# A change to a kernel

A Trainium2 kernel in raw Bass for eight cores. Each change is traced through the code before it is run; then its result is given, and at the end why.

## The inputs

From the reference program:

~~~python
kernel_name = 'mk_prb_d1_jaxref_1024_de68ec'
def setup_inputs(seed: int = 0):
    np.random.seed(seed)
    _w = jnp.asarray
    def _L0_attn_setup():
        import jax, jax.numpy as jnp
        import numpy as np
        DIM = 1024
        EPS = 1e-12
        def _rmsnorm(x, gamma):
            norm = jnp.sqrt(jnp.sum(x * x, axis=-1, keepdims=True))
            scale = jnp.asarray(np.sqrt(x.shape[-1]), x.dtype)
            return x / jnp.maximum(norm, EPS) * scale * gamma
        key = jax.random.key(seed)
        k1, k2, k3 = jax.random.split(key, 3)
        b, n, d = (2, 4096, DIM)
        x = jax.random.normal(k1, (b, n, d), dtype=jnp.float32)
        w_qkva = jax.random.normal(k2, (3 * d, d), dtype=jnp.float32) * (1.0 / np.sqrt(d))
        gamma = jnp.ones((d,), dtype=jnp.float32)
        return {'x': x, 'gamma': gamma, 'w_qkva': w_qkva}
    _L0_attn_in = _L0_attn_setup()
    def _L0_ffn_setup():
        import jax, jax.numpy as jnp
        import numpy as np
        LN_EPS = 1e-05
        def layernorm(x, g, b):
            mu = jnp.mean(x, axis=-1, keepdims=True)
            var = jnp.mean((x - mu) ** 2, axis=-1, keepdims=True)
            return (x - mu) * jax.lax.rsqrt(var + LN_EPS) * g + b
        def act_quant_fake(x):
            scale = 127.0 / jnp.clip(jnp.max(jnp.abs(x), axis=-1, keepdims=True), 1e-05)
            return jnp.clip(jnp.round(x * scale), -128.0, 127.0) / scale
        def weight_quant_fake(w):
            scale = 1.0 / jnp.clip(jnp.mean(jnp.abs(w)), 1e-05)
            return jnp.clip(jnp.round(w * scale), -1.0, 1.0) / scale
        def bitlinear(x, w, b):
            dqx = act_quant_fake(x)
            dqw = weight_quant_fake(w)
            return jnp.einsum('btd,hd->bth', dqx, dqw) + b
        key = jax.random.key(seed)
        ks = jax.random.split(key, 5)
        B, T, D, H = (8, 4096, 1024, 4096)
        return {'x': jax.random.normal(ks[0], (B, T, D), dtype=jnp.float32), 'ln1_g': jnp.ones((D,), jnp.float32), 'ln1_b': jnp.zeros((D,), jnp.float32), 'w1': jax.random.normal(ks[1], (H, D), dtype=jnp.float32) * (1.0 / np.sqrt(D)), 'b1': jax.random.normal(ks[2], (H,), dtype=jnp.float32) * 0.02, 'ln2_g': jnp.ones((H,), jnp.float32), 'ln2_b': jnp.zeros((H,), jnp.float32), 'w2': jax.random.normal(ks[3], (D, H), dtype=jnp.float32) * (1.0 / np.sqrt(H)), 'b2': jax.random.normal(ks[4], (D,), jnp.float32) * 0.02}
    _L0_ffn_in = _L0_ffn_setup()
    _d = {
        "L0_attn_x": _L0_attn_in["x"],
        "L0_attn_gamma": _L0_attn_in["gamma"],
        "L0_attn_w_qkva": _L0_attn_in["w_qkva"],
        "L0_ffn_ln1_g": _L0_ffn_in["ln1_g"],
        "L0_ffn_ln1_b": _L0_ffn_in["ln1_b"],
        "L0_ffn_w1": _L0_ffn_in["w1"],
        "L0_ffn_b1": _L0_ffn_in["b1"],
        "L0_ffn_ln2_g": _L0_ffn_in["ln2_g"],
        "L0_ffn_ln2_b": _L0_ffn_in["ln2_b"],
        "L0_ffn_w2": _L0_ffn_in["w2"],
        "L0_ffn_b2": _L0_ffn_in["b2"],
    }
    _x0 = _d["L0_attn_x"]
    _d["L0_attn_x"] = jax.random.normal(jax.random.fold_in(jax.random.key(seed), 1), (8, 4096, 1024), dtype=_x0.dtype)
    del _x0
    return _d
~~~

## The kernel

This version passes the check below. Parts that the changes do not touch are left out, as marked.

~~~python
import ml_dtypes
import numpy as np
from contextlib import ExitStack
import concourse.bass as bass
import concourse.mybir as mybir
from concourse.mybir import AluOpType as A, ActivationFunctionType as ACT
from concourse.bass_utils import run_bass_kernel_spmd
F32 = mybir.dt.float32
BF16 = mybir.dt.bfloat16
FP16 = mybir.dt.float16
FP8 = mybir.dt.float8e4
I32 = mybir.dt.int32
# ... lines 13 to 15 left out
D = 1024
H = 4096
NG = 8
NTL = 32
NSLOT = 64
# ... lines 21 to 50 left out
        return 7 + j * 13 // 32
    if j < 96:
        return 22 + (j - 32) * 24 // 64
    return 48 + (j - 96) * 15 // 32
# ... lines 55 to 64 stand in the diff
    return n if n < 4 else (n - 4) % 3
WQ_DVE = (0, 1, 3, 4, 6, 7, 9, 10, 12, 15, 16, 18, 21, 22)
WQ_ACT = (2, 5, 8, 11, 13, 14, 17, 19, 20, 23)
def build_program():
    nc = bass.Bass("TRN2", target_bir_lowering=False)
    x_h = nc.dram_tensor("x", [SEQ, D], F32, kind="ExternalInput").ap()
    wq_h = nc.dram_tensor("wq", [NWQ, 128, D], F32, kind="ExternalInput").ap()
    w1_h = nc.dram_tensor("w1", [32, 128, D], F32, kind="ExternalInput").ap()
    w2_h = nc.dram_tensor("w2", [32, 128, D], F32, kind="ExternalInput").ap()
    gam_h = nc.dram_tensor("gamma", [128, 8], F32, kind="ExternalInput").ap()
    b2_h = nc.dram_tensor("b2", [128, 8], F32, kind="ExternalInput").ap()
    g1_h = nc.dram_tensor("ln1g", [128, D], F32, kind="ExternalInput").ap()
# ... lines 77 to 84 left out
    with ExitStack() as outer:
        SEM = lambda name: outer.enter_context(nc.semaphore(name))
        SB = lambda *aa: outer.enter_context(nc.sbuf_tensor(*aa))
# ... lines 88 to 98 left out
        s_mmq = SEM("s_mmq")
# ... lines 100 to 108 left out
        s_wsgn = SEM("s_wsgn")
# ... lines 110 to 119 left out
        s_gel = SEM("s_gel")
        s_sq = SEM("s_sq")
        s_h1f = SEM("s_h1f")
# ... lines 123 to 125 left out
        s_d2 = SEM("s_d2")
        s_r2 = SEM("s_r2")
        s_q2 = SEM("s_q2")
        s_qt = [SEM(f"s_qt{c}") for c in range(4)]
        s_m2 = SEM("s_m2")
        s_t1 = SEM("s_t1")
        s_t2 = SEM("s_t2")
        s_t3 = SEM("s_t3")
        s_t4 = SEM("s_t4")
        s_sum = SEM("s_sum")
        s_ab = SEM("s_ab")
        s_bc = SEM("s_bc")
        s_be = SEM("s_be")
        s_ea = SEM("s_ea")
        s_eb = SEM("s_eb")
        s_of11 = SEM("s_of11")
        s_of12 = SEM("s_of12")
        s_of21 = SEM("s_of21")
        s_of22 = SEM("s_of22")
        s_acc11 = SEM("s_acc11")
        s_acc12 = SEM("s_acc12")
        s_acc21 = SEM("s_acc21")
        s_acc22 = SEM("s_acc22")
# ... lines 149 to 151 left out
        s_xo = [SEM(f"s_xo{r}") for r in range(4)]
        s_g2l = SEM("s_g2l")
# ... lines 154 to 156 left out
        W2T = W2F[:, :, :].bitcast(FP8).rearrange("p a (b e) -> p (a b) e", e=D)
        XB = SB("xb", [128, 3, D], F32)
        EAB = SB("eab", [128, D], F32)
# ... lines 160 to 169 left out
        SW = SB("sw", [128, 4], F32)
# ... lines 171 to 177 left out
        TA = SB("ta", [128, 16], F32)
# ... lines 179 to 183 left out
        ST_D2 = SB("st_d2", [128, 4], F32)
# ... lines 185 to 189 left out
        def ln1_scales(v, n):
            x_ready(v, n)
            if n >= 1:
                v.wait_ge(s_r1, 2 * n)
            else:
                v.wait_ge(s_wsgn, 46)
            v.scalar_tensor_tensor(U1[:, :], XS[x_slot(n)], ST_MU[:, n:n + 1], G1[:, :],
                                   A.subtract, A.mult).then_inc(s_l1x, 1)
            v.drain()
            v.scalar_tensor_tensor(U1[:, :], U1[:, :], ST_E[:, n:n + 1], BL1[:, :], A.mult, A.add)
            v.drain()
            v.reduce_max(TL[:, 0:1], U1[:, :], axis=AX, apply_absolute_value=True)
            v.drain()
            v.tensor_scalar(ST_M1[:, n:n + 1], TL[:, 0:1], 1e-5, 1.0 / 127.0, A.max, A.mult)
            v.drain()
            v.reciprocal(ST_S1[:, n:n + 1], ST_M1[:, n:n + 1])
            v.drain().then_inc(s_vd, 1)
# ... lines 207 to 211 left out
        def act_r1(sc, n):
            r = n % 2
            sc.wait_ge(s_vd, n + 1)
            if n >= 2:
                sc.wait_ge(s_xf[r], 16 * (n // 2))
            else:
                sc.wait_ge(s_tr, 31 + n)
            sc.activation(Q1H[:, r, :], U1[:, :], ACT.Identity, bias=CST[:, 2:3],
                          scale=ST_S1[:, n:n + 1]).then_inc(s_r1, 1)
            sc.activation(QX1[:, r, 1024:1152:32], ST_S1[:, n:n + 1].to_broadcast([128, 4]), ACT.Copy,
                          scale=SW[:, 0:1]).then_inc(s_r1, 1)
            sc.activation(ST_D1[:, n:n + 1], ST_M1[:, n:n + 1], ACT.Copy, scale=SW[:, 1:2]).then_inc(s_d1, 1)
# ... lines 224 to 229 left out
        with ExitStack() as stA:
            S = lambda *aa: stA.enter_context(nc.sbuf_tensor(*aa))
            WST = S("wst", [128, 4, D], F32)
            WQT = S("wqt", [128, NWQ, 8, 128], BF16)
# ... lines 234 to 240 left out
            GAM = S("gam", [128, 8], F32)
# ... lines 242 to 254 left out
            PS = [stA.enter_context(nc.psum_tensor(f"pa{b}", [128, 512], F32)) for b in range(6)]
# ... lines 256 to 259 left out
            def a_gpsimd(g):
                def wait_wq(K):
                    if K in WQ_DVE:
                        g.wait_ge(s_wqd, WQ_DVE.index(K) + 1)
                    else:
                        g.wait_ge(s_wqa, WQ_ACT.index(K) + 1)
# ... lines 266 to 279 left out
                def load_a(a):
                    if a < 8:
                        g.wait_ge(s_wsgn, a + 1)
# ... lines 283 to 287 left out
                for i in range(16):
                    load_a(8 + i)
                    g.wait_ge(s_wsgn, 8 + i + 1)
# ... lines 291 to 293 left out
                for m in range(24):
                    if m < 12:
                        g.wait_ge(s_wsgn, 32 + m + 1)
                    else:
                        g.wait_ge(s_wsgn, 32 + m + 4 + 1)
                    load_w(w2_h, m, m if m < 8 else m % 4)
                    if m == 17:
                        g.wait_ge(s_mmq, NSLOT - 8)
                        g.dma_start(G2[:, :], g2_h[:, :]).then_inc(s_g2l, 16)
# ... lines 303 to 307 left out
            def a_sync(sync):
                def load_x(m):
                    sync.dma_start(XS[m % 4], rows(x_h, m % NTL)).then_inc(s_xh[m % 4], 16)
# ... lines 311 to 334 left out
            def a_vector(v):
# ... lines 336 to 384 left out
                def norm(m):
# ... lines 386 to 389 left out
                    v.tensor_scalar(QX1[:, m % 2, 0:1024], XS[m % 4], CA[:, c:c + 1], CB[:, c:c + 1],
                                    A.mult, A.add).then_inc(s_xr, 1)
                def wq_item(K):
                    b = K % 16
                    v.wait_ge(s_wl[b], 16 * (K // 16 + 1))
                    v.tensor_tensor(
                        WQT[:, K, :, :], buf[b].rearrange("p (c e) -> p c e", c=8),
                        GAM[:, :].unsqueeze(2).to_broadcast([128, 8, 128]), A.mult).then_inc(s_wqd, 1)
                def round_item(j):
                    kind, w, c, b, loads, o = job(j)
                    v.wait_ge(s_wl[b], 16 * loads)
                    v.tensor_scalar(buf[b], buf[b], SW[:, 2 * w:2 * w + 1], MAGIC, A.mult, A.add).then_inc(s_wrnd, 1)
# ... lines 402 to 404 left out
                def mean_scale(w):
                    v.wait_ge(s_mean, w + 1)
                    v.tensor_scalar(SW[:, 2 * w + 1:2 * w + 2], PM[:, w:w + 1], 1.0 / (4096.0 * 1024.0), 1e-5,
                                    A.mult, A.max).then_inc(s_msc, 1)
# ... lines 409 to 420 left out
                for s in range(NSLOT):
# ... lines 422 to 433 left out
                    v.tensor_tensor_scan(KS[:, s % 2, :], AF[:, s % 2, :], PS[3 * (s % 2) + 1][:, :],
                                         STATE[:, j:j + 1], A.mult, A.add).then_inc(s_scan, 1)
                    v.drain()
                    v.wait_ge(s_mmq, s + 1)
                    v.tensor_tensor(AF[:, s % 2, :], PS[3 * (s % 2) + 2][:, :], KS[:, s % 2, :],
                                    A.mult).then_inc(s_mul, 1)
# ... lines 440 to 479 left out
            def a_scalar(sc):
# ... lines 481 to 496 left out
                def wq_act(K):
                    b = K % 16
                    sc.wait_ge(s_wl[b], 16 * (K // 16 + 1))
                    for c in range(8):
                        a = sc.activation(WQT[:, K, c, :], buf[b][:, 128 * c:128 * (c + 1)], ACT.Copy,
                                          scale=GAM[:, c:c + 1])
# ... lines 503 to 509 left out
                def sign_item(j):
# ... lines 511 to 516 left out
                    sc.activation(dst, buf[b], ACT.Sign, bias=CST[:, 1:2], saturate=False).then_inc(s_wsgn, 1)
# ... lines 518 to 554 left out
            def a_tensor(t):
# ... lines 556 to 567 left out
                for s in range(NSLOT):
# ... lines 569 to 587 left out
                    for q in range(3):
                        if i == 0:
                            if 3 * j + q in WQ_DVE:
                                t.wait_ge(s_wqd, WQ_DVE.index(3 * j + q) + 1)
                            else:
                                t.wait_ge(s_wqa, WQ_ACT.index(3 * j + q) + 1)
# ... lines 594 to 598 left out
                        for c in range(8):
                            mm = t.matmul(PS[3 * (s % 2) + q][:, :], WQT[:, 3 * j + q, c, :],
                                          XRF[:, i % 2, c, :], start=(c == 0), stop=(c == 7))
                        mm.then_inc((s_mma, s_mmk, s_mmq)[q], 1)
                        for m in turn.get(q, ()):
                            xr_t(m)
# ... lines 605 to 619 stand in the diff
            EB = EAB[:, 512:1024]
            B11 = W2T[:, 0:KW, 0:512]
            B12 = W2T[:, 0:KW, 512:1024]
            B21 = W2T[:, KW:2 * KW, 0:512]
            B22 = W2T[:, KW:2 * KW, 512:1024]
            T1 = W2X[:, 0, :, :]
            T2 = W2X[:, 1, :, :]
            T3 = B12
            T4 = W2X[:, 2, :, :]
            A11 = QX2F[:, 0, 0:KW, :]
            A12 = QX2F[:, 0, KW:2 * KW, :]
            A21 = QX2F[:, 1, 0:KW, :]
            A22 = QX2F[:, 1, KW:2 * KW, :]
# ... lines 633 to 639 stand in the diff
            def b_gpsimd(g):
                def stored(n):
                    s = x_slot(n)
                    g.wait_ge(s_xo[s], 16 if n < 4 else 16 * ((n - 4) // 3 + 2))
                def add_store(n):
# ... lines 645 to 650 left out
                    g.tensor_tensor(XS[s], XS[s], ATL[:, :], A.add).then_inc(s_add, 1)
                    g.wait_ge(s_add, n + 1)
                    g.dma_start(rows(out_h, n), XS[s]).then_inc(s_xo[s], 16)
                def next_x(n):
                    s = x_slot(n)
                    stored(n - 3 if n >= 7 else n - 4)
                    g.dma_start(XS[s], rows(x_h, n)).then_inc(s_xl[s], 16)
                def rsd(n):
                    r = n % 2
                    g.wait_ge(s_var, n + 1)
                    g.tensor_tensor(RSD[:, r:r + 1], VAR[:, r:r + 1], EXPO[:, :], A.pow).then_inc(s_pow, 1)
                def accumulate(n, half, ready, src, done):
                    P = n // 2
# ... lines 664 to 717 stand in the diff
                        accumulate(2 * P, 1, s_of12, EA, s_acc12)
                        if b + 5 < NTL:
                            next_x(b + 5)
                    else:
                        accumulate(2 * P, 0, s_of11, OF[:, :], s_acc11)
                        accumulate(2 * P, 1, s_of12, EA, s_acc12)
                    accumulate(2 * P + 1, 0, s_of21, OF[:, :], s_acc21)
                    accumulate(2 * P + 1, 1, s_of22, EB, s_acc22)
                g.wait_ge(s_acc11, 16 * NP)
                g.wait_ge(s_acc12, 16 * NP)
                g.wait_ge(s_acc21, 16 * NP)
                g.wait_ge(s_acc22, 16 * NP)
            def b_sync(sync):
# ... lines 731 to 734 left out
                def sp_qx2(n):
                    P, t = divmod(n, 2)
                    for c in range(4):
                        sync.wait_ge(s_q2, 4 * n + c + 1)
# ... lines 739 to 744 stand in the diff
                            QX2F[:, t, 8 * c:8 * (c + 1), :],
                            QX2O[:, 1024 * c:1024 * (c + 1)]).then_inc(s_qt[c], 16)
                for r in range(2):
                    sync.wait_ge(s_ats[r], 16 * NG)
# ... lines 749 to 753 left out
                sync.wait_ge(s_wsgn, 64)
# ... lines 755 to 765 left out
            def b_vector(v):
                def head(n):
                    r = n % 2
                    v.wait_ge(s_sq, 4 * (n + 1))
                    v.tensor_reduce(TA[:, 0:2], GT[:, r, :, :], axis=AX, op=A.add)
                    v.drain()
                    v.tensor_scalar(TA[:, 2:4], TA[:, 0:2], 1.0 / 4096.0, None, A.mult)
                    v.drain()
                    v.scalar_tensor_tensor(TA[:, 4:5], TA[:, 2:3], TA[:, 2:3], TA[:, 3:4], A.mult, A.subtract,
                                           reverse1=True)
# ... lines 776 to 782 stand in the diff
                            v.wait_ge(s_ats[h], 16 * NG)
                    for c in range(4):
# ... lines 785 to 792 stand in the diff
                    v.tensor_scalar(TA[:, 5:6], VAR[:, r:r + 1], 0.5, None, A.mult)
                    v.drain()
                    v.wait_ge(s_pow, n + 1)
                    v.scalar_tensor_tensor(TA[:, 6:7], RSD[:, r:r + 1], TA[:, 5:6], RSD[:, r:r + 1], A.mult, A.mult)
                    v.drain()
                    v.scalar_tensor_tensor(TA[:, 9:10], TA[:, 6:7], 1.5, RSD[:, r:r + 1], A.subtract, A.mult,
# ... lines 799 to 802 left out
                    v.scalar_tensor_tensor(U2[:, :], U2[:, :], TA[:, 9:10], BL2[:, :], A.mult, A.add).then_inc(s_p2, 1)
                    v.drain()
                def scales(n):
                    r = n % 2
                    v.reduce_max(TA[:, 11:12], U2[:, :], axis=AX, apply_absolute_value=True)
                    v.drain()
                    if n >= 2:
                        v.wait_ge(s_d2, n - 1)
                    v.tensor_scalar(ST_M2[:, r:r + 1], TA[:, 11:12], 1e-5, 1.0 / 127.0, A.max, A.mult)
                    v.drain()
                    v.reciprocal(ST_S2[:, r:r + 1], ST_M2[:, r:r + 1])
                    v.drain().then_inc(s_vsc, 1)
                def quant2(n):
                    for c in range(4):
# ... lines 817 to 854 stand in the diff
                head(0)
# ... lines 856 to 862 stand in the diff
                affine(1)
                scales(1)
                ln1_scales(v, 4)
                quant2(1)
# ... lines 867 to 907 stand in the diff
                    g = 4 * n + c
                    P, i = divmod(g, 8)
                    u = 2 * ((base(P) + i // 2) % 2) + i % 2
# ... lines 911 to 919 stand in the diff
                    o = 4 * n + c
# ... lines 921 to 927 stand in the diff
                    square(n, c)
                def round2(n, c):
                    r = n % 2
                    sc.wait_ge(s_vsc, n + 1)
                    if n >= 1:
                        sc.wait_ge(s_qt[c], 16 * n)
                    if c == 1:
                        if n >= 4:
                            sc.wait_ge(s_of12, n // 2 - 1)
                            sc.wait_ge(s_of22, n // 2 - 1)
                        sc.activation(ST_D2[:, n % 4:n % 4 + 1], ST_M2[:, r:r + 1], ACT.Copy,
                                      scale=SW[:, 3:4]).then_inc(s_d2, 1)
                    sc.activation(QX2O[:, 1024 * c:1024 * (c + 1)], U2[:, 1024 * c:1024 * (c + 1)], ACT.Identity,
                                  bias=CST[:, 2:3], scale=ST_S2[:, r:r + 1]).then_inc(s_r2, 1)
                def seed_b(P):
                    a, b, c, e = banks(P)
                    sc.wait_ge(s_m2, m2(P, 1))
                    sc.activation(b, a, ACT.Copy).then_inc(s_ab, 1)
                def keep_e(P):
                    a, b, c, e = banks(P)
# ... lines 948 to 958 stand in the diff
                    a, b, c, e = banks(P)
                    sc.wait_ge(s_m2, m2(P, 6))
                    sc.activation(c, b, ACT.Copy).then_inc(s_bc, 1)
                def seed_e(P):
                    a, b, c, e = banks(P)
                    sc.wait_ge(s_m2, m2(P, 7))
                    sc.activation(e, b, ACT.Copy).then_inc(s_be, 1)
                def out11(P):
                    a, b, c, e = banks(P)
                    n = 2 * P
                    sc.wait_ge(s_m2, m2(P, 2))
                    sc.wait_ge(s_d2, n + 1)
# ... lines 971 to 976 stand in the diff
                    sc.wait_ge(s_m2, m2(P, 4))
                    sc.wait_ge(s_acc11, 16 * (P + 1))
                    sc.activation(OF[:, :], b, ACT.Copy, scale=ST_D2[:, n % 4 + 1:n % 4 + 2]).then_inc(s_of21, 1)
                sc.wait_ge(s_mmq, NSLOT)
                sc.wait_ge(s_atb, NSLOT)
                first(0, 0)
                gelu(0, 1)
                act_r1(sc, 2)
                square(0, 1)
                first(0, 2)
                act_r1(sc, 3)
                first(0, 3)
                for c in range(4):
                    first(1, c)
                first(2, 0)
                for c in range(4):
                    round2(0, c)
                first(2, 1)
                first(2, 2)
                first(2, 3)
                first(3, 0)
                round2(1, 0)
                round2(1, 1)
# ... lines 1000 to 1052 stand in the diff
                    for r in range(2):
                        t.wait_ge(s_xf[r], 16 * (P + 1))
                        for q in range(4):
                            i = 4 * r + q
                            u = 2 * ((base(P) + i // 2) % 2) + i % 2
                            if i == 0:
                                if P == 0:
                                    t.wait_ge(s_wsgn, 32)
                                    t.wait_ge(s_g1l, 16 * 6)
                                    t.wait_ge(s_sig, NSLOT)
                                    t.wait_ge(s_scan, NSLOT - 1)
                                    t.wait_ge(s_mul, NSLOT - 1)
                                else:
                                    t.wait_ge(s_gel, 6 if P == 1 else 8 * P)
                            if i == 2:
                                if P == 0:
                                    t.wait_ge(s_scan, NSLOT)
                                    t.wait_ge(s_mul, NSLOT)
                                    t.wait_ge(s_xe, NTL)
                                elif P == 1:
                                    t.wait_ge(s_gel, 8)
                                else:
                                    t.wait_ge(s_of11, P - 1)
                                    t.wait_ge(s_of12, P - 1)
                                    t.wait_ge(s_of21, P - 1)
                                    t.wait_ge(s_of22, P - 1)
                            if i == 4 or i == 6:
                                t.wait_ge(s_gel, 8 * P + i - 2)
                            if q % 2 == 0:
                                o = [PP[u + h // 2][:, 512 * (h % 2):512 * (h % 2 + 1)] for h in range(4)]
                                for h in range(4):
                                    w = 512 * (q // 2)
                                    t.matmul(o[h], XF1[32 * h:32 * h + 1, r, 8, :], B1R[32 * h:32 * h + 1, w:w + 512],
                                             start=True, stop=False)
                            for h in range(2):
                                for k in range(8):
                                    mm = t.matmul(o[2 * (q % 2) + h], XF1H[:, r, k, :],
                                                  W1T[:, k, 1024 * q + 512 * h:1024 * q + 512 * (h + 1)],
                                                  start=False, stop=(k == 7))
                            mm.then_inc(s_m1, 1)
                def product(out, x, w, fresh, last):
                    for k in range(KW):
                        mm = t.matmul(out, x[:, k, :], w[:, k, :], start=(fresh and k == 0),
                                      stop=(last and k == KW - 1), skip_group_check=not fresh)
                    return mm
                def direct(out, r, half):
                    for k in range(2 * KW, 32):
                        mm = t.matmul(out, QX2F[:, r, k, :], W2T[:, k, 512 * half:512 * (half + 1)],
                                      start=False, stop=(k == 31), skip_group_check=True)
# ... lines 1102 to 1153 stand in the diff
                first(1)
                for P in range(NP):
                    second(P)
                    if P + 2 < NP:
                        first(P + 2)
# ... lines 1159 to 1206 left out
~~~

## The check

Each version is built for the chip and then run in the instruction-level simulator with its race detector on. The run must end, and the outputs must be finite and agree with the reference within bounds. A version can fail by a data race, a semaphore race, a deadlock, NaN or inf, wrong values, a read of memory that it has not written, or a refusal by the build. The simulator fills memory that was never written with NaN and refuses most reads of bytes that still belong to an earlier tile. The race detector takes semaphore waits and drains, with what follows from them, as order. Queue order serves between TensorE's matmuls and transposes, except in the row-tile case below; on another engine it does not order a compute instruction's write after an earlier compute instruction's read, whatever the distance. It also counts as data races, when nothing orders them, two engines on one PSUM bank and 32-partition quadrant, reads included; two matmuls from different row tiles of one tiling mode into one bank and quadrant; and two Pool instructions in which different Q7 cores both read or both write the same 16 partitions, the cores being counted from each operand's start partition. A wait on an engine's compute instruction covers its earlier compute instructions. Most reads of SBUF or PSUM bytes last written under another tensor's name are refused, padding included.

## Change 1, to the kernel above

~~~diff
--- before.py
+++ after.py
@@ -55,10 +55,15 @@
 SUM_SLOT = (20, 46)
 NP = NTL // 2
 KW = 12
+ND = 3
+LATE = 6
+AHEAD = (3, 2, 2, 2, 2, 2)
 STEPS = (1, 5, 6, 2, 7, 3, 4, 8)
 STEPS_END = (1, 2, 5, 6, 7, 3, 4, 8)
+def steps(P):
+    return (2, 3, 4, 8) if P < ND else STEPS_END if P == NP - 1 else STEPS
 def m2(P, step):
-    return 8 * P + (STEPS_END if P in (0, NP - 1) else STEPS).index(step) + 1
+    return sum(len(steps(p)) for p in range(P)) + steps(P).index(step) + 1
 def base(P):
     return 0 if P < 2 else (P - 1) % 2
 def x_slot(n):
@@ -605,15 +610,15 @@
         with ExitStack() as stB:
             S = lambda *aa: stB.enter_context(nc.sbuf_tensor(*aa))
             QX2F = S("qx2f", [128, 2, 32, 128], FP16)
+            U2 = S("u2", [128, H], F32)
             W2X = S("w2x", [128, 3, KW, 512], FP8)
-            H1 = S("h1", [128, 2, H], BF16)
-            SUM = S("sum", [128, 2, KW, 128], FP16)
-            QX2O = S("qx2o", [128, H], FP16)
+            H1 = S("h1", [128, 7, D], BF16)
             G2 = S("g2", [128, H], BF16)
             BL2 = S("bl2", [128, H], BF16)
-            U2 = S("u2", [128, H], F32)
             SQJ = S("sqj", [128, D], BF16)
+            SUM = S("sum", [128, 3, KW, 128], FP16)
             ATL = S("atl", [128, D], BF16)
+            QX2O = S("qx2o", [128, H], FP16)
             OF = S("of", [128, 512], F32)
             PP = [stB.enter_context(nc.psum_tensor(f"pp{b}", [128, 1024], F32)) for b in range(4)]
             EA = EAB[:, 0:512]
@@ -633,7 +638,7 @@
             S1 = SUM[:, 0, :, :]
             S2 = SUM[:, 1, :, :]
             S3 = A21
-            S4 = A11
+            S4 = SUM[:, 2, :, :]
             def banks(P):
                 u = 2 * base(P + 1)
                 return PP[u][:, 0:512], PP[u][:, 512:1024], PP[u + 1][:, 0:512], PP[u + 1][:, 512:1024]
@@ -664,54 +669,26 @@
                     g.wait_ge(ready, P + 1)
                     stored(n)
                     g.dma_start(rows(out_h, n)[:, 512 * half:512 * (half + 1)], src, accum_op=A.add).then_inc(done, 16)
-                def t1(k):
-                    g.wait_ge(s_wsgn, 32 + k + 2)
-                    g.tensor_tensor(T1[:, k:k + 2, :], B12[:, k:k + 2, :], B11[:, k:k + 2, :],
-                                    A.subtract, saturate=False).then_inc(s_t1, 1)
-                def t2(k):
-                    g.wait_ge(s_wsgn, 32 + KW + k + 2)
-                    g.wait_ge(s_t1, k // 2 + 1)
-                    g.tensor_tensor(T2[:, k:k + 2, :], B22[:, k:k + 2, :], T1[:, k:k + 2, :],
-                                    A.subtract, saturate=False).then_inc(s_t2, 1)
-                def t4(k):
-                    g.wait_ge(s_t2, k // 2 + 1)
-                    g.tensor_tensor(T4[:, k:k + 2, :], B21[:, k:k + 2, :], T2[:, k:k + 2, :],
-                                    A.subtract, saturate=False).then_inc(s_t4, 1)
-                g.wait_ge(s_mmq, NSLOT - 5)
-                for k in range(0, KW // 2, 2):
-                    t1(k)
                 g.wait_ge(s_mmq, NSLOT)
                 g.dma_start(BL2[:, :], bl2_h[:, :]).then_inc(s_bl2, 16)
-                for k in range(KW // 2, KW, 2):
-                    t1(k)
                 add_store(0)
                 rsd(0)
                 add_store(1)
                 next_x(4)
-                for k in range(0, KW, 2):
-                    t2(k)
-                    if k == 2:
-                        next_x(5)
+                next_x(5)
                 rsd(1)
                 add_store(2)
-                for k in range(0, KW, 2):
-                    t4(k)
-                    if k == 2:
-                        next_x(6)
+                next_x(6)
                 add_store(3)
                 for P in range(NP):
                     a, b = 2 * P + 2, 2 * P + 3
-                    early = P in (0, NP - 1)
                     if P < NP - 1:
-                        if early:
-                            accumulate(2 * P, 0, s_of11, OF[:, :], s_acc11)
                         rsd(a)
                         if a + 2 < NTL:
                             add_store(a + 2)
                         if a + 5 < NTL:
                             next_x(a + 5)
-                        if not early:
-                            accumulate(2 * P, 0, s_of11, OF[:, :], s_acc11)
+                        accumulate(2 * P, 0, s_of11, OF[:, :], s_acc11)
                         rsd(b)
                         if b + 2 < NTL:
                             add_store(b + 2)
@@ -739,6 +716,8 @@
                         if P >= 1:
                             if t == 0:
                                 sync.wait_ge(s_m2, m2(P - 1, 3))
+                            elif P <= ND:
+                                sync.wait_ge(s_m2, m2(P - 1, 8))
                             else:
                                 sync.wait_ge(s_m2, m2(P - 1, 7 if 8 * c + 8 <= KW else 4 if 8 * c + 8 <= 2 * KW else 8))
                         sync.dma_start_transpose(
@@ -776,7 +755,6 @@
                     v.drain()
                     v.tensor_scalar(VAR[:, r:r + 1], TA[:, 4:5], 0.0, 1e-5, A.max, A.add).then_inc(s_var, 1)
                 def center(n):
-                    r = n % 2
                     if n == 0:
                         v.wait_ge(s_g2l, 16)
                         for h in range(2):
@@ -785,8 +763,8 @@
                         e = slice(1024 * c, 1024 * (c + 1))
                         if n >= 1:
                             v.wait_ge(s_r2, 4 * (n - 1) + c + 1)
-                        p = v.scalar_tensor_tensor(U2[:, e], H1[:, r, e], TA[:, 2:3], G2[:, e], A.subtract, A.mult)
-                    p.then_inc(s_h1f, 1)
+                        v.scalar_tensor_tensor(U2[:, e], H1[:, (4 * n + c) % 7, :], TA[:, 2:3], G2[:, e],
+                                               A.subtract, A.mult).then_inc(s_h1f, 1)
                 def affine(n):
                     r = n % 2
                     v.drain()
@@ -817,38 +795,36 @@
                         v.wait_ge(s_r2, 4 * n + c + 1)
                         v.tensor_scalar(QX2O[:, 1024 * c:1024 * (c + 1)], QX2O[:, 1024 * c:1024 * (c + 1)],
                                         -HALF, None, A.add).then_inc(s_q2, 1)
-                def t3(k):
-                    v.wait_ge(s_wsgn, 32 + KW + k + KW // 2)
-                    v.wait_ge(s_t1, (k + KW // 2) // 2)
-                    v.tensor_tensor(T3[:, k:k + KW // 2, :], B22[:, k:k + KW // 2, :], B12[:, k:k + KW // 2, :],
-                                    A.subtract, saturate=False).then_inc(s_t3, 1)
+                def weight_sums(out, x, y, done):
+                    for k in range(0, KW, 3):
+                        v.tensor_tensor(out[:, k:k + 3, :], x[:, k:k + 3, :], y[:, k:k + 3, :],
+                                        A.subtract, saturate=False).then_inc(done, 1)
                 def sums(P):
                     for c in range((2 * KW + 7) // 8):
                         v.wait_ge(s_qt[c], 16 * (2 * P + 2))
-                    if P >= 1:
-                        v.wait_ge(s_m2, m2(P - 1, 6))
+                    if P > ND:
+                        v.wait_ge(s_m2, m2(P - 1, 3))
                     v.tensor_tensor(S1, A21, A22, A.add).then_inc(s_sum, 1)
                     v.drain()
                     v.tensor_tensor(S2, S1, A11, A.subtract).then_inc(s_sum, 1)
                     v.tensor_tensor(S3, A11, A21, A.subtract).then_inc(s_sum, 1)
                     v.drain()
-                def sum4(P):
-                    v.wait_ge(s_m2, m2(P, 1))
                     v.tensor_tensor(S4, A12, S2, A.subtract).then_inc(s_sum, 1)
                 def out12(P):
                     v.wait_ge(s_m2, m2(P, 3))
-                    v.wait_ge(s_ea, P + 1)
                     v.wait_ge(s_d2, 2 * P + 1)
                     n = (2 * P) % 4
-                    v.scalar_tensor_tensor(EA, banks(P)[2], ST_D2[:, n:n + 1], EA, A.mult, A.add).then_inc(s_of12, 1)
+                    c = banks(P)[2]
+                    v.wait_ge(s_ea, P - ND + 1)
+                    v.scalar_tensor_tensor(EA, c, ST_D2[:, n:n + 1], EA, A.mult, A.add).then_inc(s_of12, 1)
                 def out22(P):
                     v.wait_ge(s_m2, m2(P, 8))
-                    v.wait_ge(s_eb, P + 1)
                     v.wait_ge(s_d2, 2 * P + 2)
                     n = (2 * P + 1) % 4
-                    v.scalar_tensor_tensor(EB, banks(P)[3], ST_D2[:, n:n + 1], EB, A.mult, A.add).then_inc(s_of22, 1)
+                    e = banks(P)[3]
+                    v.wait_ge(s_eb, P - ND + 1)
+                    v.scalar_tensor_tensor(EB, e, ST_D2[:, n:n + 1], EB, A.mult, A.add).then_inc(s_of22, 1)
                 ln1_scales(v, 2)
-                t3(0)
                 ln1_scales(v, 3)
                 ln1_quant(v, 2)
                 ln1_quant(v, 3)
@@ -856,7 +832,6 @@
                 center(0)
                 affine(0)
                 scales(0)
-                t3(KW // 2)
                 head(1)
                 center(1)
                 quant2(0)
@@ -867,41 +842,45 @@
                 ln1_scales(v, 5)
                 ln1_quant(v, 4)
                 for P in range(NP):
-                    sums(P)
+                    a, b = 2 * P + 2, 2 * P + 3
+                    if ND <= P < LATE or P == NP - 1:
+                        sums(P)
                     if P == NP - 1:
-                        sum4(P)
                         out12(P)
                         out22(P)
                         break
-                    a, b = 2 * P + 2, 2 * P + 3
+                    head(a)
+                    center(a)
+                    if P >= LATE:
+                        sums(P)
                     if b + 2 < NTL:
                         ln1_quant(v, b + 2)
-                    if P == 0:
-                        sum4(P)
-                    head(a)
-                    center(a)
                     affine(a)
                     scales(a)
-                    if P == 0:
-                        out12(P)
-                        out22(P)
-                    if a + 4 < NTL:
-                        ln1_scales(v, a + 4)
+                    if P == ND - 1:
+                        weight_sums(T4, B21, T2, s_t4)
                     head(b)
                     center(b)
                     quant2(a)
-                    if P >= 1:
-                        sum4(P)
                     affine(b)
-                    if P >= 1:
+                    if P >= ND:
                         out12(P)
                     scales(b)
-                    if P >= 1:
+                    if P >= ND:
                         out22(P)
+                    if P == 0:
+                        weight_sums(T1, B12, B11, s_t1)
+                    if P == 1:
+                        weight_sums(T2, B22, T1, s_t2)
+                    if P == ND - 1:
+                        v.wait_ge(s_m2, m2(P, 8))
+                        weight_sums(T3, B22, B12, s_t3)
+                    if a + 4 < NTL:
+                        ln1_scales(v, a + 4)
+                    quant2(b)
                     if b + 4 < NTL:
                         ln1_scales(v, b + 4)
                         ln1_quant(v, a + 4)
-                    quant2(b)
             def b_scalar(sc):
                 def gelu(n, c):
                     r = n % 2
@@ -911,9 +890,9 @@
                     sc.wait_ge(s_m1, g + 1)
                     if c == 0:
                         sc.wait_ge(s_d1, n + 1)
-                    if n >= 2:
-                        sc.wait_ge(s_h1f, n - 1)
-                    sc.activation(H1[:, r, 1024 * c:1024 * (c + 1)], PP[u][:, :], ACT.Gelu,
+                    if g >= 7:
+                        sc.wait_ge(s_h1f, g - 6)
+                    sc.activation(H1[:, g % 7, :], PP[u][:, :], ACT.Gelu,
                                   scale=ST_D1[:, n:n + 1], accum_out=GT[:, r, 0, c:c + 1]).then_inc(s_gel, 1)
                 def square(n, c):
                     r = n % 2
@@ -921,7 +900,7 @@
                     sc.wait_ge(s_gel, o + 1)
                     if o >= 1:
                         sc.wait_ge(s_sq, o)
-                    sc.activation(SQJ[:, :], H1[:, r, 1024 * c:1024 * (c + 1)], ACT.Square,
+                    sc.activation(SQJ[:, :], H1[:, o % 7, :], ACT.Square,
                                   accum_out=GT[:, r, 1, c:c + 1]).then_inc(s_sq, 1)
                 def first(n, c):
                     gelu(n, c)
@@ -948,11 +927,8 @@
                     n = 2 * P
                     sc.wait_ge(s_m2, m2(P, 5))
                     sc.wait_ge(s_d2, n + 2)
-                    if P >= 1:
-                        sc.wait_ge(s_acc12, 16 * P)
-                        sc.wait_ge(s_acc22, 16 * P)
-                    else:
-                        sc.wait_ge(s_xo[3], 16)
+                    sc.wait_ge(s_acc12, 16 * P)
+                    sc.wait_ge(s_acc22, 16 * P)
                     sc.activation(EA, e, ACT.Copy, scale=ST_D2[:, n % 4:n % 4 + 1]).then_inc(s_ea, 1)
                     sc.activation(EB, e, ACT.Copy, scale=ST_D2[:, n % 4 + 1:n % 4 + 2]).then_inc(s_eb, 1)
                 def seed_c(P):
@@ -971,6 +947,23 @@
                     if P >= 1:
                         sc.wait_ge(s_acc21, 16 * P)
                     sc.activation(OF[:, :], a, ACT.Copy, scale=ST_D2[:, n % 4:n % 4 + 1]).then_inc(s_of11, 1)
+                def direct12(P):
+                    a, b, c, e = banks(P)
+                    n = 2 * P
+                    sc.wait_ge(s_m2, m2(P, 3))
+                    if P == 0:
+                        sc.wait_ge(s_xo[3], 16)
+                    else:
+                        sc.wait_ge(s_acc12, 16 * P)
+                    sc.activation(EA, c, ACT.Copy, scale=ST_D2[:, n % 4:n % 4 + 1]).then_inc(s_of12, 1)
+                def direct22(P):
+                    a, b, c, e = banks(P)
+                    n = 2 * P
+                    sc.wait_ge(s_m2, m2(P, 8))
+                    sc.wait_ge(s_d2, n + 2)
+                    if P >= 1:
+                        sc.wait_ge(s_acc22, 16 * P)
+                    sc.activation(EB, e, ACT.Copy, scale=ST_D2[:, n % 4 + 1:n % 4 + 2]).then_inc(s_of22, 1)
                 def out21(P):
                     a, b, c, e = banks(P)
                     n = 2 * P
@@ -1000,53 +993,50 @@
                 first(3, 1)
                 round2(1, 2)
                 round2(1, 3)
+                act_r1(sc, 4)
                 first(3, 2)
-                act_r1(sc, 4)
+                act_r1(sc, 5)
                 first(3, 3)
-                act_r1(sc, 5)
                 for P in range(NP):
                     n = 2 * P
-                    seed_b(P)
-                    if P in (0, NP - 1):
+                    if P == NP - 1:
+                        seed_b(P)
                         out11(P)
                         keep_e(P)
                         seed_c(P)
                         seed_e(P)
                         out21(P)
-                        if P == NP - 1:
-                            break
+                        break
+                    if P < ND:
                         for c in range(4):
                             round2(n + 2, c)
-                        act_r1(sc, n + 6)
-                        first(n + 4, 0)
-                        first(n + 4, 1)
+                        out11(P)
+                        direct12(P)
+                        out21(P)
+                        direct22(P)
+                    else:
+                        seed_b(P)
+                        keep_e(P)
+                        seed_c(P)
                         for c in range(4):
-                            round2(n + 3, c)
-                        first(n + 4, 2)
-                        first(n + 4, 3)
-                        first(n + 5, 0)
-                        act_r1(sc, n + 7)
-                        for c in range(1, 4):
-                            first(n + 5, c)
-                        continue
-                    keep_e(P)
-                    seed_c(P)
+                            round2(n + 2, c)
+                        out11(P)
+                        seed_e(P)
+                        out21(P)
+                    ahead = AHEAD[P] if P < len(AHEAD) else 0
+                    if n + 4 < NTL:
+                        for c in range(ahead):
+                            first(n + 4, c)
                     for c in range(4):
-                        round2(n + 2, c)
-                    out11(P)
-                    seed_e(P)
+                        round2(n + 3, c)
                     if n + 6 < NTL:
                         act_r1(sc, n + 6)
-                    out21(P)
-                    for c in range(4):
-                        round2(n + 3, c)
                     if n + 4 < NTL:
-                        for c in range(4):
+                        for c in range(ahead, 4):
                             first(n + 4, c)
-                        first(n + 5, 0)
                         if n + 7 < NTL:
                             act_r1(sc, n + 7)
-                        for c in range(1, 4):
+                        for c in range(4):
                             first(n + 5, c)
             def b_tensor(t):
                 def first(P):
@@ -1102,52 +1092,62 @@
                     return mm
                 def second(P):
                     a, b, c, e = banks(P)
-                    for step in (STEPS_END if P in (0, NP - 1) else STEPS):
+                    t.wait_ge(s_gel, min(8 * P + 14, 4 * NTL))
+                    if P == 0:
+                        t.wait_ge(s_wsgn, 64)
+                    if P < ND:
+                        for step, out, r, half in ((2, a, 0, 0), (3, c, 0, 1), (4, b, 1, 0), (8, e, 1, 1)):
+                            for h in range(4):
+                                t.wait_ge(s_qt[h], 16 * (2 * P + r + 1))
+                                for k in range(8 * h, 8 * (h + 1)):
+                                    mm = t.matmul(out, QX2F[:, r, k, :], W2T[:, k, 512 * half:512 * (half + 1)],
+                                                  start=(k == 0), stop=(k == 31))
+                            mm.then_inc(s_m2, 1)
+                        return
+                    p = P - ND
+                    for step in steps(P):
                         if step == 1:
-                            if P == 0:
-                                t.wait_ge(s_wsgn, 64)
-                            t.wait_ge(s_gel, min(8 * P + 14, 4 * NTL))
                             for h in range((KW + 7) // 8):
                                 t.wait_ge(s_qt[h], 16 * (2 * P + 1))
                             mm = product(a, A11, B11, True, True)
                         if step == 5:
-                            t.wait_ge(s_sum, 4 * P + 1)
-                            if P == 0:
-                                t.wait_ge(s_t1, KW // 2)
+                            t.wait_ge(s_sum, 4 * p + 1)
+                            if p == 0:
+                                t.wait_ge(s_t1, KW // 3)
                             mm = product(e, S1, T1, True, True)
                         if step == 6:
-                            t.wait_ge(s_sum, 4 * P + 2)
-                            t.wait_ge(s_ab, P + 1)
-                            if P == 0:
-                                t.wait_ge(s_t2, KW // 2)
+                            t.wait_ge(s_sum, 4 * p + 2)
+                            t.wait_ge(s_ab, p + 1)
+                            if p == 0:
+                                t.wait_ge(s_t2, KW // 3)
                             mm = product(b, S2, T2, False, True)
                         if step == 2:
-                            t.wait_ge(s_ab, P + 1)
+                            t.wait_ge(s_ab, p + 1)
                             for h in range(4):
                                 t.wait_ge(s_qt[h], 16 * (2 * P + 1))
                             product(a, A12, B21, False, False)
                             mm = direct(a, 0, 0)
                         if step == 7:
-                            t.wait_ge(s_sum, 4 * P + 3)
-                            t.wait_ge(s_bc, P + 1)
-                            if P == 0:
-                                t.wait_ge(s_t3, 2)
+                            t.wait_ge(s_sum, 4 * p + 3)
+                            t.wait_ge(s_bc, p + 1)
+                            if p == 0:
+                                t.wait_ge(s_t3, KW // 3)
                             mm = product(b, S3, T3, False, True)
                         if step == 3:
-                            t.wait_ge(s_sum, 4 * P + 4)
-                            t.wait_ge(s_bc, P + 1)
+                            t.wait_ge(s_sum, 4 * p + 4)
+                            t.wait_ge(s_bc, p + 1)
                             product(c, S4, B22, False, False)
                             mm = direct(c, 0, 1)
                         if step == 4:
-                            t.wait_ge(s_be, P + 1)
+                            t.wait_ge(s_be, p + 1)
                             t.wait_ge(s_qt[3], 16 * (2 * P + 2))
-                            if P == 0:
-                                t.wait_ge(s_t4, KW // 2)
+                            if p == 0:
+                                t.wait_ge(s_t4, KW // 3)
                             product(b, A22, T4, False, False)
                             mm = direct(b, 1, 0)
                         if step == 8:
-                            t.wait_ge(s_ea, P + 1)
-                            t.wait_ge(s_eb, P + 1)
+                            t.wait_ge(s_ea, p + 1)
+                            t.wait_ge(s_eb, p + 1)
                             mm = direct(e, 1, 1)
                         mm.then_inc(s_m2, 1)
                 first(0)
~~~

### Trace

1. Hunks in order.
 - Constants: `ND`, `LATE`, `AHEAD`, `steps(P)`; `m2` becomes a prefix sum.
 - Phase-B SBUF: `U2` moves up, `H1` becomes a ring of 7 × D, `SUM` gets a third plane, `QX2O` moves down; `S4` leaves `A11` for `SUM[:, 2]`.
 - Pool: `t1/t2/t4` go, and the first accumulate moves after `rsd(a)`.
 - Sync: extra wait `m2(P - 1, 8)` for `P <= ND`.
 - Vector: `center` increments `s_h1f` per chunk; `weight_sums`; new order of `sums`, outputs and ln1.
 - Scalar: ring waits, `direct12/direct22`, new order.
 - Tensor: plain product for `P < 3`; counters use `p = P - ND`.

2. Counts. `m2` lengths are 4,4,4,8,...: `m2(0,2)=1`, `m2(2,8)=12`, `m2(3,1)=13`. `second` issues 2,3,4,8, one `s_m2` each. Steps 1, 5, 6 and 7 are asked for only by `sums`, `seed_*` and `keep_e`, all with P ≥ 3, so `.index` never misses. `s_ab`, `s_bc`, `s_be`, `s_ea`, `s_eb` and `s_sum` start at P = 3 and are waited on as p+1 or 4p+k. `weight_sums` steps 0,3,6,9: four increments against `KW // 3` = 4.

3. Layout in KiB per partition. Phase A starts with WST 16 and WQT 24·8·128·2 = 48, so WQT is 16–64. Phase B was QX2F 0–16, W2X 16–34, H1 34–50, SUM 50–56, QX2O 56–64, G2 64–72, BL2 72–80, U2 80–96, SQJ 96–98, ATL 98–100, OF 100–102. It becomes QX2F 0–16, U2 16–32, W2X 32–50, H1 50–64, G2 64–72, BL2 72–80, SQJ 80–82, SUM 82–91, ATL 91–93, QX2O 93–101, OF 101–103. G2 and BL2, filled early, stay put. Growth is 1 KiB.

4. Who still uses those bytes? H1 and U2 lie inside WQT. Scalar waits `s_mmq, NSLOT` before its first gelu, and vector reaches `center(0)` through `s_sq`. From 80 upward the phase-A owners are left out. QX2O is written after `s_vsc`, behind `center(0)`, which keeps `v.wait_ge(s_ats[h], 16 * NG)`. SUM is first written at P = 3 by vector, also after it. OF is also written after it. SQJ is the early one: its write follows `s_mmq` and `s_atb` at NSLOT and gelu's `s_m1`, with no `s_ats`. Old U2 at 80 did have the `s_ats` wait. If an outgoing DMA source sits at 80–82, this races; the deciding lines 234–254 are not printed, so it stays a risk.

5. H1 ring. Gelu g writes slot g % 7 after `s_h1f >= g - 6`, meaning center chunk g−7 is done. Center reads `(4 * n + c) % 7`: same index. Square's read of the old slot is finished because `head` waited on `s_sq` before that center. GT[r] is reused two tokens on: for c=0, g−7 = 4(n−2)+1, so `head(n-2)` is past.

6. Can the ring stall? g=14 needs 8 (`center(1)`). g=15 is `first(3,3)` and needs 9, the first chunk of `center(2)` at vector P=0. Vector gets there after `quant2(1)` (round2(1,·), issued earlier) and `ln1_scales(5)`, which needs `act_r1(4)`, now placed ahead of `first(3,2)`. `ln1_quant(4)` follows. No cycle. In general `first(n+4, 2)` needs 4n+12, all of `center(a)`, which `round2(n+2)` already required. `first(n+4, 3)` needs one chunk of `center(b)`, and it follows round2(n+3) on scalar. `first(n+5, 3)` needs `center(n+4)` chunk 0, in vector's next trip; the scalar work that everything before that there depends on is already issued.

7. Trip P=0. Scalar: round2(2), out11, direct12, out21, direct22, three firsts, round2(3). Round2(2) needs `scales(2)`, so `s_pow` 3. Pool now does `rsd(2)` before the accumulate that waits on out11, which removes the possible cycle. out21 needs `s_acc11` 16, after `add_store(4)` and `next_x(7)`; those rest on token 4, loaded and used by ln1 earlier, on sync's `load_at(4)` and on `affine(2)`, which needs `rsd(2)`. `second(0)` needs `s_gel` 14, already issued. `first(2)` waits at i=2 for the four outputs of P=0, all issued before `first(4,0)`. The sync order of loads is left out; the dependencies that show point backwards.

8. P=2 on vector: `v.wait_ge(s_m2, m2(P, 8))` = 12 before T3 overwrites B12. `second(2)` needs tokens 4 and 5, quantized in trip 1, and `s_gel` 30. g=29 needs `s_h1f` 23, `center(5)`, also trip 1. So the wait is met, and all plain reads of B12 are over. T1's read of B12 was in trip 0, with drains since. T2 reads T1 and T4 reads T2 a trip later, with drains between. The removed `s_wsgn` waits: sign items are issued by scalar in phase A and vector has since waited on later scalar work. T values stay within ±4, exact in FP8.

9. Does out21 read ST_D2 without a wait? The earlier `keep_e` wait on `s_d2, n + 2` is gone for P < 3, and `direct22` has it only afterwards. But out21 waits for step 4, which waited on `s_qt` of token 2P+1, hence `s_q2`, hence `s_r2` of round2(2P+1), which follows the D2 write on scalar. Ordered.

10. `s_of12` and `s_of22` change incrementing engine. Vector's first is `out12(3)` behind `s_ea` 1, from `keep_e(3)`, later on scalar than direct12(2). Same for `s_eb`. EA reuse waits on `s_acc12`/`s_acc22`, and on `s_xo[3]` at P=0. No semaphore race.

11. QX2F and SUM reuse. `sums(P)` for P>3 waits `m2(P - 1, 3)`; in STEPS, 5, 6 and 7 precede 3, so S1, S2, S3 and S4 are all read. S2 is drained before S4 reads it, and S1's read of A21 before S3 overwrites it. The t=0 transposes wait on step 3, last reader of plane 0 in both lists; t=1 waits on 8 for P ≤ 3. For later P, 7, 4, 8 match: chunk 1 straddles A21 and A22, and 7 precedes 4.

12. PSUM. `s_gel` 8P+14 covers i=0,1,4,5 of `first(P+1)`, the users of the `banks(P)` pair. The Trainium skill says a PSUM bank and quadrant must not be touched by two engines at once; direct12 reads c while PE writes b or e, other banks. Plain groups begin with `start=(k == 0)`, each in its own bank, so no clear reaches another open group.

13. Later trips. `sums` at P = 3..5 needs token 2P+1's transposes, which wait on the previous pair's steps 7 and 4 only, whose seeds scalar has done. From P=6 `sums` follows `center(a)`, whose round2 and gelu are from the trip before. `ln1_scales(a+4)` precedes `act_r1(n+6)`, and `ln1_scales(b+4)` follows it. At P=15 `keep_e` waits `s_acc12` 240, met by 15 accumulates. No cycle appears.

14. Forecast. No fault is established. The riskiest checked access is T3 over B12, closed by `v.wait_ge(s_m2, m2(P, 8))`. What remains is a possible race of SQJ in its new place over an unprinted phase-A tensor, and less likely an unseen sync order. A pass is the likelier result.

Verdict before the run: it passes the check (chance of passing: 75 in 100).

### Result

The version passed the check. It also gave the right result on a Trainium2 chip.

## Why change 1 passed

A near version failed with a data race:

~~~text
RaceCondition: Single-core race (core 0)
WRITE(g2) without proper synchronization with prior op READ(xrf) which is PE instruction #1691, but this WRITE is only synchronized with PE instructions through #1658. The current op is SDMA packets on SWDGE queue 0 (qPoolDynamic) engines 0,1,2,3,4,5,6,7,8,9,10,11,12,13,14,15 (#128 on engine 0).
Prior Instruction I-9233 :  PE Matmult out=[dt.float32@pa5_set:[[512, 128], [1, 512]]] in=[dt.bfloat16@xrf_set+4096:[[8192, 128], [1, 512]], dt.bfloat16@wqt_set+11264:[[24576, 128], [1, 128]]] start_tensor_calc=True stop_tensor_calc=False tile_size=(128, 128) tile_position=(0, 0) 
[cut]
~~~

From that version to this one:

~~~diff
--- before.py
+++ after.py
@@ -58,4 +58,5 @@
 ND = 3
 LATE = 6
+AHEAD = (3, 2, 2, 2, 2, 2)
 STEPS = (1, 5, 6, 2, 7, 3, 4, 8)
 STEPS_END = (1, 2, 5, 6, 7, 3, 4, 8)
@@ -610,13 +611,13 @@
             S = lambda *aa: stB.enter_context(nc.sbuf_tensor(*aa))
             QX2F = S("qx2f", [128, 2, 32, 128], FP16)
+            U2 = S("u2", [128, H], F32)
             W2X = S("w2x", [128, 3, KW, 512], FP8)
             H1 = S("h1", [128, 7, D], BF16)
-            SUM = S("sum", [128, 3, KW, 128], FP16)
-            QX2O = S("qx2o", [128, H], FP16)
             G2 = S("g2", [128, H], BF16)
             BL2 = S("bl2", [128, H], BF16)
-            U2 = S("u2", [128, H], F32)
             SQJ = S("sqj", [128, D], BF16)
+            SUM = S("sum", [128, 3, KW, 128], FP16)
             ATL = S("atl", [128, D], BF16)
+            QX2O = S("qx2o", [128, H], FP16)
             OF = S("of", [128, 512], F32)
             PP = [stB.enter_context(nc.psum_tensor(f"pp{b}", [128, 1024], F32)) for b in range(4)]
@@ -857,9 +858,5 @@
                     affine(a)
                     scales(a)
-                    if P == 0:
-                        weight_sums(T1, B12, B11, s_t1)
-                    if P == 1:
-                        weight_sums(T2, B22, T1, s_t2)
-                    if P == 2:
+                    if P == ND - 1:
                         weight_sums(T4, B21, T2, s_t4)
                     head(b)
@@ -872,4 +869,8 @@
                     if P >= ND:
                         out22(P)
+                    if P == 0:
+                        weight_sums(T1, B12, B11, s_t1)
+                    if P == 1:
+                        weight_sums(T2, B22, T1, s_t2)
                     if P == ND - 1:
                         v.wait_ge(s_m2, m2(P, 8))
@@ -1023,5 +1024,5 @@
                         seed_e(P)
                         out21(P)
-                    ahead = 4 if P < ND else 2 if P < LATE else 0
+                    ahead = AHEAD[P] if P < len(AHEAD) else 0
                     if n + 4 < NTL:
                         for c in range(ahead):
~~~

The easiest place to break was the early load of `G2`. Pool issues it during phase A, right after `g.wait_ge(s_mmq, NSLOT - 8)`, which is 56 of 64 slots, so its bytes must be free of later PE reads.

The order `QX2F`, `U2`, `W2X`, `H1` keeps it right: 16 + 16 + 18 + 14 = 64 KiB per partition, so `G2` stays at 64–72, where the kernel before the change had it. The matmuls read `XRF[:, i % 2, c, :]`; likely `XRF` follows `WQT` at 64–80, with plane 0 at 64–72 and no reader of that plane in the last eight slots.

In the near version `SUM` and `QX2O` stood before `G2`: 16 + 18 + 14 + 9 + 8 = 65 KiB, so `G2` lay at 65–73. The message names the write of `g2` against a PE read at `xrf_set+4096`, the first block of plane 1; 72–73 is exactly that 1 KiB. Its weights at `wqt_set+11264` are item 11, so j = 3 and q = 2, and `pa5` means an odd slot, likely 59, after the 56 waited for. The rule, from the check and the message, is that a write needs a wait covering an earlier reader on another engine. How the near version behaves on a chip is not shown.

The trace in hindsight. The forecast was right. Step 3 decided it, with "G2 and BL2, filled early, stay put", but it named neither the `XRF` reader nor the partial wait.

Step 2 is false: "asked for only by `sums`, `seed_*` and `keep_e`". The sync transposes also ask for step 7, through `m2(P - 1, 7 ...)`, still with a pair of 3 or more; `sums` asks for step 3.

Step 13 is false twice. "steps 7 and 4 only" fails at P = 3, where `P <= ND` waits on step 8. "From P=6 `sums` follows `center(a)`" fails at P = 15, which calls `sums` first.

Step 4's SQJ doubt rested on left-out lines, and it skipped the moved `ATL`; the pass settles both for the simulator.

To carry over. When tensors of a later phase are reordered or resized, add up the start of each one that is loaded before the earlier phase ends, and check that its partial wait covers every reader of the old bytes there.
